# Softplus in the delta preparation: the logarithm gets its own buffer and a masking stage on the vector engine between the scalar and GpSimd stages

A Trainium2 kernel in raw Bass, reviewed for correctness before it was run.

## The reference

~~~python
import numpy as np
import jax
import jax.numpy as jnp
def _softmax(x, axis=-1):
    return jax.nn.softmax(x, axis=axis)
def _gelu(x):
    return jax.nn.gelu(x, approximate=True)
def _silu(x):
    return jax.nn.silu(x)
def _sigmoid(x):
    return jax.nn.sigmoid(x)
def _layernorm(x, axis=-1, eps=1e-05):
    m = jnp.mean(x, axis=axis, keepdims=True)
    v = jnp.var(x, axis=axis, keepdims=True)
    return (x - m) / jnp.sqrt(v + eps)
def _scatter_add(tgt, idx, src, axis=0):
    return tgt.at[idx].add(src)
def _segment_sum(src, seg, n):
    return jax.ops.segment_sum(src, seg, n)
kernel_name = 'mk_seq_postln_d1_jaxref_r4_2cc779'
def setup_inputs(seed: int=0):
    np.random.seed(seed)
    _w = jnp.asarray
    def _L0_attn_setup():
        import jax, jax.numpy as jnp
        import numpy as np
        D_MODEL = 256
        D_STATE = 16
        D_CONV = 4
        D_INNER = 2 * D_MODEL
        DT_RANK = (D_MODEL + 15) // 16
        BATCH, SEQLEN = (2, 256)
        def _forward(hidden_states, in_proj_w, conv_w, conv_b, x_proj_w, dt_proj_w, dt_proj_b, A_log, D, out_proj_w):
            B, L, _ = hidden_states.shape
            xz = hidden_states @ in_proj_w.T
            x, z = jnp.split(xz, 2, axis=-1)
            xc = jnp.transpose(x, (0, 2, 1))
            xc = jax.lax.conv_general_dilated(xc, conv_w, window_strides=(1,), padding=[(D_CONV - 1, 0)], feature_group_count=D_INNER, dimension_numbers=('NCH', 'OIH', 'NCH')) + conv_b[None, :, None]
            xc = jax.nn.silu(xc)
            u = jnp.transpose(xc, (0, 2, 1)).astype(jnp.float32)
            x_dbl = u @ x_proj_w.T
            dt_low, Bp, Cp = jnp.split(x_dbl, [DT_RANK, DT_RANK + D_STATE], axis=-1)
            dt = dt_low @ dt_proj_w.T + dt_proj_b
            delta = jax.nn.softplus(dt + dt_proj_b)
            A = -jnp.exp(A_log.astype(jnp.float32))
            dA = jnp.exp(jnp.einsum('bld,dn->lbdn', delta, A))
            dBu = jnp.einsum('bld,bln,bld->lbdn', delta, Bp.astype(jnp.float32), u)
            C_t = jnp.transpose(Cp.astype(jnp.float32), (1, 0, 2))
            def step(state, inp):
                a, b, c = inp
                state = a * state + b
                y = jnp.einsum('bdn,bn->bd', state, c)
                return (state, y)
            x0 = jnp.zeros((B, D_INNER, D_STATE), jnp.float32)
            _, ys = jax.lax.scan(step, x0, (dA, dBu, C_t))
            y = jnp.transpose(ys, (1, 0, 2))
            y = y + u * D.astype(jnp.float32)
            y = y * jax.nn.silu(z.astype(jnp.float32))
            y = y.astype(hidden_states.dtype)
            return y @ out_proj_w.T
        key = jax.random.key(seed)
        ks = jax.random.split(key, 8)
        s = lambda k, shape, scale=0.02: jax.random.normal(k, shape, jnp.float32) * scale
        return {'hidden_states': jax.random.normal(ks[0], (BATCH, SEQLEN, D_MODEL), jnp.float32), 'in_proj_w': s(ks[1], (2 * D_INNER, D_MODEL)), 'conv_w': s(ks[2], (D_INNER, 1, D_CONV), 0.3), 'conv_b': jnp.zeros((D_INNER,), jnp.float32), 'x_proj_w': s(ks[3], (DT_RANK + 2 * D_STATE, D_INNER)), 'dt_proj_w': s(ks[4], (D_INNER, DT_RANK), 0.1), 'dt_proj_b': jax.random.uniform(ks[5], (D_INNER,), jnp.float32, minval=-5.0, maxval=-2.0), 'A_log': jnp.log(jnp.broadcast_to(jnp.arange(1, D_STATE + 1, dtype=jnp.float32), (D_INNER, D_STATE))), 'D': jnp.ones((D_INNER,), jnp.float32), 'out_proj_w': s(ks[6], (D_MODEL, D_INNER))}
    _L0_attn_in = _L0_attn_setup()
    def _L0_ffn_setup():
        import jax, jax.numpy as jnp
        import numpy as np
        B, S, D = (4, 512, 256)
        N_EXPERTS, EXPERT_SIZE = (16, 64)
        WIDTH = N_EXPERTS * EXPERT_SIZE
        key = jax.random.key(seed)
        k_x, k_w1, k_w2, k_g = jax.random.split(key, 4)
        x = jax.random.normal(k_x, (B, S, D), dtype=jnp.float32)
        w1 = jax.random.normal(k_w1, (D, WIDTH), dtype=jnp.float32) / np.sqrt(D).astype(np.float32)
        b1 = jnp.zeros((WIDTH,), dtype=jnp.float32)
        w2 = jax.random.normal(k_w2, (WIDTH, D), dtype=jnp.float32) / np.sqrt(WIDTH).astype(np.float32)
        b2 = jnp.zeros((D,), dtype=jnp.float32)
        return {'x': x, 'w1': w1, 'b1': b1, 'w2': w2, 'b2': b2}
    _L0_ffn_in = _L0_ffn_setup()
    _d = {'L0_attn_hidden_states': _L0_attn_in['hidden_states'], 'L0_attn_in_proj_w': _L0_attn_in['in_proj_w'], 'L0_attn_conv_w': _L0_attn_in['conv_w'], 'L0_attn_conv_b': _L0_attn_in['conv_b'], 'L0_attn_x_proj_w': _L0_attn_in['x_proj_w'], 'L0_attn_dt_proj_w': _L0_attn_in['dt_proj_w'], 'L0_attn_dt_proj_b': _L0_attn_in['dt_proj_b'], 'L0_attn_A_log': _L0_attn_in['A_log'], 'L0_attn_D': _L0_attn_in['D'], 'L0_attn_out_proj_w': _L0_attn_in['out_proj_w'], 'L0_ffn_w1': _L0_ffn_in['w1'], 'L0_ffn_b1': _L0_ffn_in['b1'], 'L0_ffn_w2': _L0_ffn_in['w2'], 'L0_ffn_b2': _L0_ffn_in['b2']}
    _x0 = _d['L0_attn_hidden_states']
    _d['L0_attn_hidden_states'] = jax.random.normal(jax.random.fold_in(jax.random.key(seed), 1), (4, 1024, 256), dtype=_x0.dtype)
    del _x0
    return _d
def reference(L0_attn_hidden_states, L0_attn_in_proj_w, L0_attn_conv_w, L0_attn_conv_b, L0_attn_x_proj_w, L0_attn_dt_proj_w, L0_attn_dt_proj_b, L0_attn_A_log, L0_attn_D, L0_attn_out_proj_w, L0_ffn_w1, L0_ffn_b1, L0_ffn_w2, L0_ffn_b2):
    def _L0_attn_ref(hidden_states, in_proj_w, conv_w, conv_b, x_proj_w, dt_proj_w, dt_proj_b, A_log, D, out_proj_w):
        import jax, jax.numpy as jnp
        import numpy as np
        D_MODEL = 256
        D_STATE = 16
        D_CONV = 4
        D_INNER = 2 * D_MODEL
        DT_RANK = (D_MODEL + 15) // 16
        BATCH, SEQLEN = (2, 256)
        def _forward(hidden_states, in_proj_w, conv_w, conv_b, x_proj_w, dt_proj_w, dt_proj_b, A_log, D, out_proj_w):
            B, L, _ = hidden_states.shape
            xz = hidden_states @ in_proj_w.T
            x, z = jnp.split(xz, 2, axis=-1)
            xc = jnp.transpose(x, (0, 2, 1))
            xc = jax.lax.conv_general_dilated(xc, conv_w, window_strides=(1,), padding=[(D_CONV - 1, 0)], feature_group_count=D_INNER, dimension_numbers=('NCH', 'OIH', 'NCH')) + conv_b[None, :, None]
            xc = jax.nn.silu(xc)
            u = jnp.transpose(xc, (0, 2, 1)).astype(jnp.float32)
            x_dbl = u @ x_proj_w.T
            dt_low, Bp, Cp = jnp.split(x_dbl, [DT_RANK, DT_RANK + D_STATE], axis=-1)
            dt = dt_low @ dt_proj_w.T + dt_proj_b
            delta = jax.nn.softplus(dt + dt_proj_b)
            A = -jnp.exp(A_log.astype(jnp.float32))
            dA = jnp.exp(jnp.einsum('bld,dn->lbdn', delta, A))
            dBu = jnp.einsum('bld,bln,bld->lbdn', delta, Bp.astype(jnp.float32), u)
            C_t = jnp.transpose(Cp.astype(jnp.float32), (1, 0, 2))
            def step(state, inp):
                a, b, c = inp
                state = a * state + b
                y = jnp.einsum('bdn,bn->bd', state, c)
                return (state, y)
            x0 = jnp.zeros((B, D_INNER, D_STATE), jnp.float32)
            _, ys = jax.lax.scan(step, x0, (dA, dBu, C_t))
            y = jnp.transpose(ys, (1, 0, 2))
            y = y + u * D.astype(jnp.float32)
            y = y * jax.nn.silu(z.astype(jnp.float32))
            y = y.astype(hidden_states.dtype)
            return y @ out_proj_w.T
        return _forward(hidden_states, in_proj_w, conv_w, conv_b, x_proj_w, dt_proj_w, dt_proj_b, A_log, D, out_proj_w)
    def _L0_ffn_ref(x, w1, b1, w2, b2):
        import jax, jax.numpy as jnp
        import numpy as np
        B, S, D = (4, 512, 256)
        N_EXPERTS, EXPERT_SIZE = (16, 64)
        WIDTH = N_EXPERTS * EXPERT_SIZE
        h = jax.nn.relu(jnp.einsum('bsd,dw->bsw', x, w1) + b1)
        return jnp.einsum('bsw,wd->bsd', h, w2) + b2
    x = L0_attn_hidden_states
    x = _layernorm(x + _L0_attn_ref(x, L0_attn_in_proj_w, L0_attn_conv_w, L0_attn_conv_b, L0_attn_x_proj_w, L0_attn_dt_proj_w, L0_attn_dt_proj_b, L0_attn_A_log, L0_attn_D, L0_attn_out_proj_w), axis=-1)
    x = _layernorm(x + _L0_ffn_ref(x, L0_ffn_w1, L0_ffn_b1, L0_ffn_w2, L0_ffn_b2), axis=-1)
    return x
_drawn_inputs = setup_inputs
def setup_inputs(seed=0):
    import zlib
    import numpy as np
    out = dict(_drawn_inputs(seed))
    spreads = {'L0_attn_conv_b': (0.0, 0.8),
     'L0_attn_D': (1.0, 0.6),
     'L0_ffn_b1': (0.0, 0.1),
     'L0_ffn_b2': (0.0, 0.1)}
    factors = {'L0_attn_in_proj_w': 6.111,
     'L0_attn_conv_w': 6.415,
     'L0_attn_x_proj_w': 8.0,
     'L0_attn_dt_proj_w': 8.0,
     'L0_attn_dt_proj_b': 8.0,
     'L0_attn_A_log': 8.0,
     'L0_attn_out_proj_w': 5.717}
    for name, (base, spread) in spreads.items():
        noise = np.random.default_rng([zlib.crc32(name.encode()), seed]).standard_normal(out[name].shape)
        drawn = base * np.exp(spread * noise) if base else spread * noise
        out[name] = jnp.asarray(drawn.astype(out[name].dtype))
    for name, factor in factors.items():
        out[name] = (out[name] * factor).astype(out[name].dtype)
    return out
~~~

## The kernel before

This version passed the check below.

~~~python
import numpy as np
import concourse.bass as bass
from concourse import mybir
from contextlib import ExitStack
F32 = mybir.dt.float32
ALU = mybir.AluOpType
ACT = mybir.ActivationFunctionType
P = 128
BATCH, SEQ, DM = 4, 1024, 256
DI, NS, RK, TAPS = 512, 16, 16, 4
FW = 1024
L = 512
UNITS = BATCH * SEQ // L
KT = DI // P
MT = DM // P
LT = L // P
WT = FW // P
XR = RK + 2 * NS
PW = 2 * P
QS = NS * KT
EPS = 1e-5
HALO = TAPS - 1
B_RING, DB_RING = 4, 4
X_AT = 0
XD_AT, CT_AT, DT_AT = 6, 7, 8
LN_AT, DELTA_AT, DU_AT = 12, 13, 14
UD_AT = 12
Z_AT = 14
Y_AT = (1, 8)
O_AT = (2, 9)
T_AT = (4, 11)
F1A_AT = (5, 12)
F1B_AT = (6, 13)
F2_AT = (7, 14)
N2_AT = (8, 15)
def build(nc, x_d, xT_d, winT_d, convw_d, convb_d, xpT_d, dtT_d, dtb_d, alog_d, dskip_d, woT_d, w1_d, b1_d, w2_d,
          b2_d, out_d):
    bscr_d = nc.dram_tensor("b_rows", [UNITS, NS, L], F32, kind="Internal").ap()
    x_rows = x_d.rearrange("b (h q t p) m -> (b h) q p t m", h=SEQ // L, t=2, p=P)
    out_rows = out_d.rearrange("b (h q t p) m -> (b h) q p t m", h=SEQ // L, t=2, p=P)
    xT_cols = xT_d.rearrange("(c p) l -> p c l", p=P)
    ctx = ExitStack()
    with ctx:
        def sb(name, shape):
            return ctx.enter_context(nc.sbuf_tensor(name, shape, F32))
        def ps(name, shape):
            return ctx.enter_context(nc.psum_tensor(name, shape, F32))
        def sem(name):
            return ctx.enter_context(nc.semaphore(name))
        winT = sb("winT", [P, MT, 2 * DI])
        xpT = sb("xpT", [P, KT, XR])
        dtT = sb("dtT", [RK + 1, DI])
        woT = sb("woT", [P, KT, DM])
        w1 = sb("w1", [P, MT, FW])
        w2 = sb("w2", [P, WT, DM])
        b1 = sb("b1", [P, WT])
        b2 = sb("b2", [P, DM])
        convw = sb("convw", [P, KT, TAPS])
        convb = sb("convb", [P, KT])
        A = sb("A", [P, KT, NS])
        dskip = sb("dskip", [P, KT])
        ident = sb("ident", [P, P])
        diagD = sb("diagD", [P, KT, P])
        one = sb("one", [P, 1])
        mhalf = sb("mhalf", [P, 2])
        xT = sb("xT", [P, MT, L])
        xs = sb("xs", [P, KT, HALO + L])
        cv = sb("cv", [P, 2, L])
        sg = sb("sg", [P, 2, L])
        u = sb("u", [P, KT, L])
        xd = sb("xd", [XR, L])
        dtl = sb("dtl", [RK + 1, L])
        sp_t = sb("sp_t", [P, KT, L])
        sp_w = sb("sp_w", [P, 2, L])
        delta = sb("delta", [P, 2, KT, L])
        du = sb("du", [P, 2, KT, L])
        ct = sb("ct", [P, 2, LT, NS])
        bbc = sb("bbc", [P, B_RING, L])
        dbu = sb("dbu", [P, DB_RING, L])
        h = sb("h", [P, 2, KT, L])
        state = sb("state", [P, QS])
        acc = sb("acc", [P, 2, LT, DI])
        zg = sb("zg", [P, 2, KT, PW])
        xTz = sb("xTz", [P, 2, MT, PW])
        xres = sb("xres", [P, 2, 2, DM])
        r1 = sb("r1", [P, 2, DM])
        x1 = sb("x1", [P, 2, DM])
        x1b = sb("x1b", [P, 2, DM])
        x1T = sb("x1T", [P, MT, PW])
        hid = sb("hid", [P, WT, PW])
        r2 = sb("r2", [P, 2, DM])
        y2 = sb("y2", [P, 2, 2, DM])
        st1 = sb("st1", [P, 2, 6])
        mv1 = sb("mv1", [P, 2, 2])
        rs1 = sb("rs1", [P, 2])
        st2 = sb("st2", [P, 2, 6])
        mv2 = sb("mv2", [P, 2, 2])
        rs2 = sb("rs2", [P, 2])
        dA = [ps(f"dA{i}", [P, L]) for i in range(2)]
        hT = [ps(f"hT{i}", [P, DI]) for i in range(2)]
        pp = ps("pp", [P, 2, L])
        po = ps("po", [P, 1024])
        s_load = sem("s_load")
        s_const = sem("s_const")
        s_a = sem("s_a")
        s_chain = sem("s_chain")
        s_ach = sem("s_ach")
        s_xt = sem("s_xt")
        s_x = sem("s_x")
        s_halo = sem("s_halo")
        s_xs = sem("s_xs")
        s_c = sem("s_c")
        s_s = sem("s_s")
        s_u = sem("s_u")
        s_xd = sem("s_xd")
        s_xdc = sem("s_xdc")
        s_bs = sem("s_bs")
        s_ctp = sem("s_ctp")
        s_ct = sem("s_ct")
        s_dt = sem("s_dt")
        s_sp = sem("s_sp")
        s_spv = sem("s_spv")
        s_delta = sem("s_delta")
        s_du = sem("s_du")
        s_udp = sem("s_udp")
        s_ud = sem("s_ud")
        s_b = [sem(f"s_b{i}") for i in range(B_RING)]
        s_da = sem("s_da")
        s_db = sem("s_db")
        s_scan = sem("s_scan")
        s_save = sem("s_save")
        s_ht = sem("s_ht")
        s_acc = sem("s_acc")
        s_xz = [sem(f"s_xz{i}") for i in range(2)]
        s_xr = [sem(f"s_xr{i}") for i in range(2)]
        s_z = sem("s_z")
        s_ln = sem("s_ln")
        s_half = sem("s_half")
        s_var1 = sem("s_var1")
        s_rs1 = sem("s_rs1")
        s_var2 = sem("s_var2")
        s_rs2 = sem("s_rs2")
        s_zs = sem("s_zs")
        s_zg = sem("s_zg")
        s_yt = sem("s_yt")
        s_yg = sem("s_yg")
        s_o = sem("s_o")
        s_r1 = sem("s_r1")
        s_x1 = sem("s_x1")
        s_x1b = sem("s_x1b")
        s_tp = sem("s_tp")
        s_x1T = sem("s_x1T")
        s_f1 = sem("s_f1")
        s_hid = sem("s_hid")
        s_f2 = sem("s_f2")
        s_r2 = sem("s_r2")
        s_y2 = sem("s_y2")
        s_out = [sem(f"s_out{i}") for i in range(2)]
        def has_main(s):
            return 0 <= s < UNITS
        def has_prep(s):
            return s + 1 < UNITS
        def has_post(s):
            return s >= 1
        block = ctx.enter_context(nc.Block())
        LOADS = 13
        @block.sync
        def _(sp):
            sp.dma_start(winT[:], winT_d.rearrange("(c p) n -> p c n", p=P)).then_inc(s_load, 16)
            sp.dma_start(xT[:], xT_cols[:, :, 0:L]).then_inc(s_xt, 16)
            sp.dma_start(convw[:], convw_d.rearrange("(k p) a t -> p k (a t)", p=P)).then_inc(s_load, 16)
            sp.dma_start(convb[:], convb_d).then_inc(s_load, 16)
            sp.dma_start(dskip[:], dskip_d).then_inc(s_load, 16)
            sp.dma_start(A[:], alog_d.rearrange("(k p) n -> p k n", p=P)).then_inc(s_load, 16)
            sp.dma_start(xpT[:], xpT_d.rearrange("(k p) n -> p k n", p=P)).then_inc(s_load, 16)
            sp.dma_start(dtT[0:RK, :], dtT_d).then_inc(s_load, 16)
            sp.dma_start(dtT[RK:RK + 1, :], dtb_d.rearrange("(a n) -> a n", a=1)).then_inc(s_load, 16)
            sp.dma_start(woT[:], woT_d.rearrange("(k p) n -> p k n", p=P)).then_inc(s_load, 16)
            sp.dma_start(w1[:], w1_d.rearrange("(c p) n -> p c n", p=P)).then_inc(s_load, 16)
            sp.dma_start(b1[:], b1_d).then_inc(s_load, 16)
            sp.dma_start(w2[:], w2_d.rearrange("(w p) n -> p w n", p=P)).then_inc(s_load, 16)
            sp.dma_start(b2[:], b2_d.rearrange("(a n) -> a n", a=1).broadcast_to([P, DM])).then_inc(s_load, 16)
            def load_b(t):
                g, n = divmod(t, NS)
                if t >= B_RING:
                    sp.wait_ge(s_db, KT * (t - B_RING + 1))
                if n == 0:
                    sp.wait_ge(s_bs, 16 * (g + 1))
                sp.dma_start(bbc[:, t % B_RING, :], bscr_d[g, n:n + 1, :].broadcast_to([P, L])).then_inc(
                    s_b[t % B_RING], 16)
            for s in range(-1, UNITS + 1):
                for n in range(NS):
                    ahead = NS * s + n + B_RING - 1
                    if has_prep(s):
                        v = s + 1
                        if n == X_AT + KT and v + 1 < UNITS:
                            sp.wait_ge(s_x, KT * (v + 1))
                            sp.dma_start(xT[:], xT_cols[:, :, (v + 1) * L:(v + 2) * L]).then_inc(s_xt, 16)
                        if n == CT_AT:
                            sp.wait_ge(s_xdc, 2 * (v + 1))
                            sp.dma_start(bscr_d[v], xd[RK:RK + NS, :]).then_inc(s_bs, 16)
                    if 0 <= ahead < UNITS * NS and (s < UNITS):
                        load_b(ahead)
                    if has_main(s) and n in (Z_AT - 2, Z_AT - 1):
                        p = n - (Z_AT - 2)
                        if s >= 1:
                            sp.wait_ge(s_z, 2 * (s - 1) + p + 1)
                        at = s * L + p * PW
                        sp.dma_start(xTz[:, p], xT_cols[:, :, at:at + PW]).then_inc(s_xz[p], 16)
                        if s >= 1:
                            sp.wait_ge(s_r1, 2 * (s - 1) + p + 1)
                        sp.dma_start(xres[:, p], x_rows[s, p]).then_inc(s_xr[p], 16)
                    if has_post(s) and n in N2_AT:
                        p = N2_AT.index(n)
                        sp.wait_ge(s_y2, 2 * (2 * (s - 1) + p + 1))
                        sp.dma_start(out_rows[s - 1, p], y2[:, p]).then_inc(s_out[p], 16)
            for p in range(2):
                sp.wait_ge(s_out[p], 16 * UNITS)
        @block.gpsimd
        def _(gp):
            nc.gpsimd.memset(ident[:], 0.0).then_inc(s_a, 1)
            nc.gpsimd.memset(dtl[:], 2.0).then_inc(s_const, 1)
            nc.gpsimd.memset(one[:], 1.0).then_inc(s_const, 1)
            nc.gpsimd.memset(mhalf[:], -0.5).then_inc(s_const, 1)
            gp.wait_ge(s_a, 1)
            nc.gpsimd.affine_select(out=ident[:], in_=ident[:], compare_op=ALU.not_equal, fill=1.0, base=0,
                                    pattern=[[-1, P]], channel_multiplier=1).then_inc(s_const, 1)
            for s in range(-1, UNITS + 1):
                for n in range(NS):
                    for k in range(KT):
                        if has_main(s):
                            i = QS * s + KT * n + k
                            t = NS * s + n
                            if k == 0:
                                gp.wait_ge(s_b[t % B_RING], 16 * (t // B_RING + 1))
                            if n == 0:
                                gp.wait_ge(s_du, KT * s + k + 1)
                            if i >= DB_RING:
                                gp.wait_ge(s_scan, i - DB_RING + 1)
                            nc.gpsimd.tensor_tensor(dbu[:, i % DB_RING, :], du[:, s % 2, k, :],
                                                    bbc[:, t % B_RING, :], ALU.mult).then_inc(s_db, 1)
                        if has_prep(s):
                            v = s + 1
                            if n == DELTA_AT:
                                if k == 0:
                                    gp.wait_ge(s_ln, v + 1)
                                nc.gpsimd.tensor_tensor(delta[:, v % 2, k, :], delta[:, v % 2, k, :], sp_t[:, k, :],
                                                        ALU.add).then_inc(s_delta, 1)
                            if n == DU_AT:
                                gp.wait_ge(s_delta, KT * v + k + 1)
                                nc.gpsimd.tensor_tensor(du[:, v % 2, k, :], delta[:, v % 2, k, :], u[:, k, :],
                                                        ALU.mult).then_inc(s_du, 1)
                        if has_post(s) and k == 3 and n in O_AT:
                            gp.wait_ge(s_var1, 2 * (s - 1) + O_AT.index(n) + 1)
                            nc.gpsimd.tensor_tensor(rs1[:], rs1[:], mhalf[:], ALU.pow).then_inc(s_rs1, 1)
                        if has_post(s) and k == 1 and n in N2_AT:
                            gp.wait_ge(s_var2, 2 * (s - 1) + N2_AT.index(n) + 1)
                            nc.gpsimd.tensor_tensor(rs2[:], rs2[:], mhalf[:], ALU.pow).then_inc(s_rs2, 1)
                        if has_post(s) and k == 1 and n in T_AT:
                            p = T_AT.index(n)
                            q = 2 * (s - 1) + p
                            gp.wait_ge(s_x1, 2 * (q + 1))
                            if q >= 1:
                                gp.wait_ge(s_r2, q)
                            if q == 0:
                                gp.wait_ge(s_load, 16 * LOADS)
                            nc.gpsimd.tensor_tensor(x1b[:], x1[:], b2[:].unsqueeze(1).broadcast_to([P, 2, DM]),
                                                    ALU.add).then_inc(s_x1b, 1)
        @block.scalar
        def _(act):
            own = [0]
            def link(ins):
                own[0] += 1
                ins.then_inc(s_ach, 1)
                act.wait_ge(s_ach, own[0])
            act.wait_ge(s_load, 16 * LOADS)
            act.wait_ge(s_const, 4)
            act.wait_ge(s_half, 2)
            link(nc.scalar.activation(A[:], A[:], ACT.Exp))
            link(nc.scalar.activation(A[:], A[:], ACT.Copy, scale=-1.0))
            for s in range(-1, UNITS + 1):
                v = s + 1
                for n in range(NS):
                    for k in range(KT):
                        if has_main(s):
                            i = QS * s + KT * n + k
                            if n == 0:
                                act.wait_ge(s_delta, KT * s + k + 1)
                            if i >= 2:
                                act.wait_ge(s_scan, i - 1)
                            nc.scalar.activation(dA[i % 2][:, :], delta[:, s % 2, k, :], ACT.Exp,
                                                 scale=A[:, k, n:n + 1]).then_inc(s_da, 1)
                        if has_prep(s) and X_AT <= n < X_AT + KT:
                            c = n - X_AT
                            if k == 0:
                                act.wait_ge(s_x, KT * v + c + 1)
                                act.wait_ge(s_halo, v + 1)
                                nc.scalar.activation(xs[:, c, HALO:], pp[:, c % 2, :], ACT.Copy).then_inc(s_xs, 1)
                            if k == 1:
                                if KT * v + c >= 2:
                                    act.wait_ge(s_u, KT * v + c - 1)
                                nc.scalar.activation(cv[:, c % 2, :], pp[:, c % 2, :], ACT.Identity,
                                                     bias=convb[:, c:c + 1],
                                                     scale=convw[:, c, HALO:TAPS]).then_inc(s_xs, 1)
                            if k == 3:
                                act.wait_ge(s_c, KT * v + c + 1)
                                nc.scalar.activation(sg[:, c % 2, :], cv[:, c % 2, :], ACT.Tanh).then_inc(s_s, 1)
                        if has_prep(s) and n == XD_AT and k == 2:
                            act.wait_ge(s_xd, v + 1)
                            if v >= 1:
                                act.wait_ge(s_bs, 16 * v)
                            nc.scalar.activation(xd[:, :], pp[0:XR, 0, :], ACT.Copy).then_inc(s_xdc, 1)
                            nc.scalar.activation(dtl[0:RK, :], pp[0:RK, 0, :], ACT.Copy).then_inc(s_xdc, 1)
                        if has_prep(s) and n == CT_AT and k == 2:
                            act.wait_ge(s_ctp, v + 1)
                            nc.scalar.activation(
                                ct[:, v % 2], pp[:, 1, 0:LT * XR].rearrange("p (t r) -> p t r", r=XR)[:, :, RK + NS:XR],
                                ACT.Copy).then_inc(s_ct, 1)
                        if has_prep(s) and DT_AT <= n < DT_AT + KT and k == 1:
                            c = n - DT_AT
                            m = KT * v + c
                            act.wait_ge(s_dt, m + 1)
                            if v:
                                act.wait_ge(s_delta, KT * v)
                            if m >= 2:
                                act.wait_ge(s_spv, 2 * (m - 1))
                            link(nc.scalar.activation(sp_t[:, c, :], pp[:, c % 2, :], ACT.Abs))
                            link(nc.scalar.activation(sp_t[:, c, :], sp_t[:, c, :], ACT.Exp, scale=-1.0))
                            nc.scalar.activation(sp_w[:, c % 2, :], sp_t[:, c, :], ACT.Identity,
                                                 bias=one[:, 0:1]).then_inc(s_sp, 1)
                        if has_prep(s) and n == LN_AT and k == 2:
                            act.wait_ge(s_spv, 2 * KT * (v + 1))
                            nc.scalar.activation(sp_t[:], sp_t[:], ACT.Ln, bias=one[:, 0:1]).then_inc(s_ln, 1)
                        if has_prep(s) and n in (UD_AT, UD_AT + 1) and k in (1, 3):
                            t = 2 * (n - UD_AT) + (k == 3)
                            act.wait_ge(s_udp, LT * v + t + 1)
                            if v >= 2:
                                act.wait_ge(s_yt, 2 * (v - 1))
                            nc.scalar.activation(acc[:, v % 2, t, :], pp[:, t % 2, :], ACT.Copy).then_inc(s_ud, 1)
                        if has_main(s) and n in (Z_AT, Z_AT + 1) and k == 2:
                            p = n - Z_AT
                            act.wait_ge(s_z, 2 * s + p + 1)
                            if s >= 1:
                                act.wait_ge(s_o, 2 * (s - 1) + p + 1)
                            nc.scalar.activation(zg[:, p].rearrange("p k l -> p (k l)"),
                                                 pp[:, :, :].rearrange("p a l -> p (a l)"), ACT.Tanh,
                                                 scale=0.5).then_inc(s_zs, 1)
                        if has_post(s):
                            w = s - 1
                            if n in T_AT and k == 2:
                                q = 2 * w + T_AT.index(n)
                                act.wait_ge(s_tp, q + 1)
                                nc.scalar.activation(x1T[:], po[:, 0:MT * PW].rearrange("p (c l) -> p c l", c=MT),
                                                     ACT.Copy).then_inc(s_x1T, 1)
                            for half, at in enumerate((F1A_AT, F1B_AT)):
                                if n in at and k >= 2:
                                    q = 2 * w + at.index(n)
                                    act.wait_ge(s_f1, 2 * q + half + 1)
                                    for a in (2 * (k - 2), 2 * (k - 2) + 1):
                                        t = 4 * half + a
                                        nc.scalar.activation(hid[:, t, :], po[:, a * PW:(a + 1) * PW], ACT.Relu,
                                                             bias=b1[:, t:t + 1]).then_inc(s_hid, 1)
        @block.vector
        def _(dve):
            own = [0]
            def link(ins):
                own[0] += 1
                ins.then_inc(s_chain, 1)
                dve.wait_ge(s_chain, own[0])
            def accumulate(g, n, t):
                j = QS * g + LT * n + t
                dve.wait_ge(s_ht, j + 1)
                if n == 0:
                    dve.wait_ge(s_ud, LT * g + t + 1)
                    dve.wait_ge(s_ct, g + 1)
                else:
                    dve.wait_ge(s_acc, j - LT + 1)
                nc.vector.scalar_tensor_tensor(out=acc[:, g % 2, t, :], in0=hT[j % 2][:, :],
                                               scalar=ct[:, g % 2, t, n:n + 1], in1=acc[:, g % 2, t, :],
                                               op0=ALU.mult, op1=ALU.add).then_inc(s_acc, 1)
            def row_moments(src, stats, mv, rs, s_var):
                nc.vector.bn_stats(stats[:, 0, :], src[:, 0, :])
                link(nc.vector.bn_stats(stats[:, 1, :], src[:, 1, :]))
                nc.vector.bn_aggr(mv[:, 0, :], stats[:, 0, :])
                link(nc.vector.bn_aggr(mv[:, 1, :], stats[:, 1, :]))
                nc.vector.tensor_scalar(rs[:], mv[:, :, 1], EPS, None, ALU.add).then_inc(s_var, 1)
            def normalize(out, src, mv, rs, s_out):
                for t in range(2):
                    nc.vector.tensor_scalar(out[:, t, :], src[:, t, :], mv[:, t, 0:1], rs[:, t:t + 1],
                                            ALU.subtract, ALU.mult).then_inc(s_out, 1)
            dve.wait_ge(s_load, 16 * LOADS)
            dve.wait_ge(s_const, 4)
            nc.vector.tensor_scalar(convw[:], convw[:], 0.5, None, ALU.mult).then_inc(s_half, 1)
            nc.vector.tensor_scalar(convb[:], convb[:], 0.5, None, ALU.mult).then_inc(s_half, 1)
            nc.vector.tensor_scalar(woT[:], woT[:], 0.5, None, ALU.mult).then_inc(s_half, 1)
            dve.wait_ge(s_half, 3)
            for k in range(KT):
                nc.vector.tensor_scalar(diagD[:, k, :], ident[:], dskip[:, k:k + 1], None, ALU.mult).then_inc(s_const, 1)
            for s in range(-1, UNITS + 1):
                v = s + 1
                if has_prep(s):
                    if v % 2 == 0:
                        if v:
                            dve.wait_ge(s_c, KT * v)
                        nc.vector.memset(xs[:, :, 0:HALO], 0.0).then_inc(s_halo, 1)
                    else:
                        dve.wait_ge(s_xs, 2 * KT * v)
                        nc.vector.tensor_copy(xs[:, :, 0:HALO], xs[:, :, L:L + HALO]).then_inc(s_halo, 1)
                for n in range(NS):
                    for k in range(KT):
                        if has_main(s):
                            i = QS * s + KT * n + k
                            dve.wait_ge(s_da, i + 1)
                            dve.wait_ge(s_db, i + 1)
                            if QS * s + KT * n >= 2 * KT:
                                dve.wait_ge(s_ht, QS * s + KT * (n - 1))
                            first = s % 2 == 0
                            if not first:
                                dve.wait_ge(s_save, NS * (s // 2) + n + 1)
                            nc.vector.tensor_tensor_scan(h[:, n % 2, k, :], dA[i % 2][:, :], dbu[:, i % DB_RING, :],
                                                         0.0 if first else state[:, KT * n + k:KT * n + k + 1],
                                                         ALU.mult, ALU.add).then_inc(s_scan, 1)
                        m, g = (n - 1, s) if n else (NS - 1, s - 1)
                        if has_main(g):
                            if k == 0 and g % 2 == 0:
                                dve.wait_ge(s_scan, QS * g + KT * (m + 1))
                                nc.vector.tensor_copy(state[:, KT * m:KT * (m + 1)].unsqueeze(2),
                                                      h[:, m % 2, :, L - 1:L]).then_inc(s_save, 1)
                            accumulate(g, m, k)
                        if has_prep(s) and X_AT <= n < X_AT + KT and k == 2:
                            c = n - X_AT
                            dve.wait_ge(s_xs, 2 * (KT * v + c + 1))
                            dve.wait_ge(s_halo, v + 1)
                            for j in range(1, TAPS):
                                tap = (nc.vector.scalar_tensor_tensor(
                                    out=cv[:, c % 2, :], in0=xs[:, c, HALO - j:HALO - j + L],
                                    scalar=convw[:, c, HALO - j:TAPS - j], in1=cv[:, c % 2, :],
                                    op0=ALU.mult, op1=ALU.add))
                                if j < HALO:
                                    link(tap)
                            tap.then_inc(s_c, 1)
                        if has_prep(s) and X_AT < n <= X_AT + KT and k == 1:
                            c = n - 1 - X_AT
                            dve.wait_ge(s_s, KT * v + c + 1)
                            if v:
                                dve.wait_ge(s_udp, LT * v)
                            nc.vector.scalar_tensor_tensor(out=u[:, c, :], in0=sg[:, c % 2, :], scalar=1.0,
                                                           in1=cv[:, c % 2, :], op0=ALU.add,
                                                           op1=ALU.mult).then_inc(s_u, 1)
                        if has_prep(s) and DT_AT <= n < DT_AT + KT and k == 2:
                            c = n - DT_AT
                            m1 = KT * v + c
                            dve.wait_ge(s_sp, m1 + 1)
                            nc.vector.scalar_tensor_tensor(out=sp_w[:, c % 2, :], in0=sp_w[:, c % 2, :], scalar=1.0,
                                                           in1=sp_t[:, c, :], op0=ALU.subtract,
                                                           op1=ALU.subtract).then_inc(s_spv, 1)
                            dve.wait_ge(s_spv, 2 * m1 + 1)
                            nc.vector.scalar_tensor_tensor(out=delta[:, v % 2, c, :], in0=pp[:, c % 2, :], scalar=0.0,
                                                           in1=sp_w[:, c % 2, :], op0=ALU.max,
                                                           op1=ALU.subtract).then_inc(s_spv, 1)
                        if has_main(s) and n in (Z_AT, Z_AT + 1) and k == 3:
                            p = n - Z_AT
                            dve.wait_ge(s_zs, 2 * s + p + 1)
                            nc.vector.scalar_tensor_tensor(
                                out=zg[:, p].rearrange("p k l -> p (k l)"), in0=zg[:, p].rearrange("p k l -> p (k l)"),
                                scalar=1.0, in1=pp[:, :, :].rearrange("p a l -> p (a l)"), op0=ALU.add,
                                op1=ALU.mult).then_inc(s_zg, 1)
                        if has_post(s):
                            w = s - 1
                            if n in Y_AT and k == 3:
                                p = Y_AT.index(n)
                                q = 2 * w + p
                                dve.wait_ge(s_yt, q + 1)
                                dve.wait_ge(s_zg, q + 1)
                                nc.vector.tensor_tensor(zg[:, p].rearrange("p k l -> p (k l)"), po[:, :],
                                                        zg[:, p].rearrange("p k l -> p (k l)"),
                                                        ALU.mult).then_inc(s_yg, 1)
                            if n in O_AT and k == 2:
                                p = O_AT.index(n)
                                q = 2 * w + p
                                dve.wait_ge(s_o, q + 1)
                                dve.wait_ge(s_xr[p], 16 * (w + 1))
                                nc.vector.tensor_tensor(r1[:].rearrange("p t m -> p (t m)"), po[:, 0:2 * DM],
                                                        xres[:, p].rearrange("p t m -> p (t m)"),
                                                        ALU.add).then_inc(s_r1, 1)
                                dve.wait_ge(s_r1, q + 1)
                                row_moments(r1, st1, mv1, rs1, s_var1)
                            if n - 1 in O_AT and k == 1:
                                q = 2 * w + O_AT.index(n - 1)
                                dve.wait_ge(s_rs1, q + 1)
                                if q >= 1:
                                    dve.wait_ge(s_x1b, q)
                                normalize(x1, r1, mv1, rs1, s_x1)
                            if n in N2_AT and k == 0:
                                q = 2 * w + N2_AT.index(n)
                                dve.wait_ge(s_f2, q + 1)
                                dve.wait_ge(s_x1b, q + 1)
                                nc.vector.tensor_tensor(r2[:].rearrange("p t m -> p (t m)"), po[:, 0:2 * DM],
                                                        x1b[:].rearrange("p t m -> p (t m)"),
                                                        ALU.add).then_inc(s_r2, 1)
                                dve.wait_ge(s_r2, q + 1)
                                row_moments(r2, st2, mv2, rs2, s_var2)
                            if n in N2_AT and k == 3:
                                p = N2_AT.index(n)
                                dve.wait_ge(s_rs2, 2 * w + p + 1)
                                if w >= 1:
                                    dve.wait_ge(s_out[p], 16 * w)
                                normalize(y2[:, p], r2, mv2, rs2, s_y2)
        @block.tensor
        def _(pe):
            def mm(out, lhsT, rhs, start=True, stop=True):
                return nc.tensor.matmul(out, lhsT, rhs, start=start, stop=stop)
            pe.wait_ge(s_load, 16 * LOADS)
            pe.wait_ge(s_const, 4 + KT)
            pe.wait_ge(s_half, 3)
            for s in range(-1, UNITS + 1):
                v = s + 1
                for n in range(NS):
                    for k in range(KT):
                        g, m = (s, n - 1) if n else (s - 1, NS - 1)
                        if has_main(g):
                            t = k
                            j = QS * g + LT * m + t
                            pe.wait_ge(s_scan, QS * g + KT * (m + 1))
                            if j >= 2:
                                pe.wait_ge(s_acc, j - 1)
                            for c in range(KT):
                                last = nc.tensor.transpose(hT[j % 2][:, c * P:(c + 1) * P],
                                                           h[:, m % 2, c, t * P:(t + 1) * P], ident[:])
                            last.then_inc(s_ht, 1)
                        if has_prep(s) and X_AT <= n < X_AT + KT and k == 0:
                            c = n - X_AT
                            if c == 0:
                                pe.wait_ge(s_xt, 16 * (v + 1))
                                if s >= 1:
                                    pe.wait_ge(s_zg, 2 * s)
                                if v:
                                    pe.wait_ge(s_ud, LT * v)
                            if c >= 2:
                                pe.wait_ge(s_xs, 2 * (KT * v + c - 1))
                            for a in range(MT):
                                last = mm(pp[:, c % 2, :], winT[:, a, c * P:(c + 1) * P], xT[:, a, :],
                                          a == 0, a == MT - 1)
                            last.then_inc(s_x, 1)
                        if has_prep(s) and n == XD_AT and k == 0:
                            pe.wait_ge(s_u, KT * (v + 1))
                            pe.wait_ge(s_xs, 2 * KT * (v + 1))
                            for c in range(KT):
                                last = mm(pp[0:XR, 0, :], xpT[:, c, :], u[:, c, :], c == 0, c == KT - 1)
                            last.then_inc(s_xd, 1)
                        if has_prep(s) and n == CT_AT and k == 0:
                            pe.wait_ge(s_xdc, 2 * (v + 1))
                            for t in range(LT):
                                last = nc.tensor.transpose(pp[:, 1, t * XR:(t + 1) * XR], xd[:, t * P:(t + 1) * P],
                                                           ident[0:XR, 0:XR])
                            last.then_inc(s_ctp, 1)
                        if has_prep(s) and DT_AT <= n < DT_AT + KT and k == 0:
                            c = n - DT_AT
                            if c == 1:
                                pe.wait_ge(s_ct, v + 1)
                            if c >= 2:
                                pe.wait_ge(s_spv, 2 * (KT * v + c - 1))
                            mm(pp[:, c % 2, :], dtT[:, c * P:(c + 1) * P], dtl[:, :]).then_inc(s_dt, 1)
                        if has_prep(s) and n in (UD_AT, UD_AT + 1) and k in (0, 2):
                            t = 2 * (n - UD_AT) + (k == 2)
                            if t < 2:
                                pe.wait_ge(s_spv, 2 * (KT * v + KT - 1 + t))
                            else:
                                pe.wait_ge(s_ud, LT * v + t - 1)
                            for c in range(KT):
                                last = mm(pp[:, t % 2, c * P:(c + 1) * P], u[:, c, t * P:(t + 1) * P], diagD[:, c, :])
                            last.then_inc(s_udp, 1)
                        if has_main(s) and n in (Z_AT, Z_AT + 1) and k == 0:
                            p = n - Z_AT
                            pe.wait_ge(s_xz[p], 16 * (s + 1))
                            if p:
                                pe.wait_ge(s_zg, 2 * s + 1)
                            elif has_prep(s):
                                pe.wait_ge(s_ud, LT * (v + 1))
                            for c in range(KT):
                                for a in range(MT):
                                    last = mm(pp[:, c // 2, (c % 2) * PW:(c % 2 + 1) * PW],
                                              winT[:, a, DI + c * P:DI + (c + 1) * P], xTz[:, p, a, :],
                                              a == 0, a == MT - 1)
                            last.then_inc(s_z, 1)
                        if has_post(s):
                            w = s - 1
                            if n in Y_AT and k == 1:
                                p = Y_AT.index(n)
                                q = 2 * w + p
                                pe.wait_ge(s_acc, QS * (w + 1))
                                if q:
                                    pe.wait_ge(s_r2, q)
                                for c in range(KT):
                                    for t in range(2):
                                        last = nc.tensor.transpose(po[:, c * PW + t * P:c * PW + (t + 1) * P],
                                                                   acc[:, w % 2, 2 * p + t, c * P:(c + 1) * P],
                                                                   ident[:])
                                last.then_inc(s_yt, 1)
                            if n in O_AT and k == 0:
                                p = O_AT.index(n)
                                q = 2 * w + p
                                pe.wait_ge(s_yg, q + 1)
                                for t in range(2):
                                    for c in range(KT):
                                        last = mm(po[:, t * DM:(t + 1) * DM], zg[:, p, c, t * P:(t + 1) * P],
                                                  woT[:, c, :], c == 0, c == KT - 1)
                                last.then_inc(s_o, 1)
                            if n in T_AT and k == 0:
                                q = 2 * w + T_AT.index(n)
                                pe.wait_ge(s_x1, 2 * (q + 1))
                                for a in range(MT):
                                    for t in range(2):
                                        last = nc.tensor.transpose(po[:, a * PW + t * P:a * PW + (t + 1) * P],
                                                                   x1[:, t, a * P:(a + 1) * P], ident[:])
                                last.then_inc(s_tp, 1)
                            for half, at in enumerate((F1A_AT, F1B_AT)):
                                if n in at and k == 0:
                                    q = 2 * w + at.index(n)
                                    if half == 0:
                                        pe.wait_ge(s_x1T, q + 1)
                                    else:
                                        pe.wait_ge(s_hid, WT * q + WT // 2)
                                    for a in range(WT // 2):
                                        t = WT // 2 * half + a
                                        for c in range(MT):
                                            last = mm(po[:, a * PW:(a + 1) * PW], w1[:, c, t * P:(t + 1) * P],
                                                      x1T[:, c, :], c == 0, c == MT - 1)
                                    last.then_inc(s_f1, 1)
                            if n in F2_AT and k == 0:
                                q = 2 * w + F2_AT.index(n)
                                pe.wait_ge(s_hid, WT * (q + 1))
                                for t in range(2):
                                    for a in range(WT):
                                        last = mm(po[:, t * DM:(t + 1) * DM], hid[:, a, t * P:(t + 1) * P],
                                                  w2[:, a, :], a == 0, a == WT - 1)
                                last.then_inc(s_f2, 1)
def kernel(**inputs):
    import concourse.bacc as bacc
    from concourse.bass_utils import run_bass_kernel_spmd
    get = {name: np.asarray(a) for name, a in inputs.items()}
    x = get["L0_attn_hidden_states"]
    arrays = {
        "x": x,
        "xT": x.reshape(BATCH * SEQ, DM).T,
        "winT": get["L0_attn_in_proj_w"].T,
        "conv_w": get["L0_attn_conv_w"],
        "conv_b": get["L0_attn_conv_b"],
        "xpT": get["L0_attn_x_proj_w"].T,
        "dtT": get["L0_attn_dt_proj_w"].T,
        "dt_b": get["L0_attn_dt_proj_b"],
        "A_log": get["L0_attn_A_log"],
        "D": get["L0_attn_D"],
        "woT": get["L0_attn_out_proj_w"].T,
        "w1": get["L0_ffn_w1"],
        "b1": get["L0_ffn_b1"],
        "w2": get["L0_ffn_w2"],
        "b2": get["L0_ffn_b2"],
    }
    for name in ("conv_b", "D", "b1"):
        arrays[name] = arrays[name].reshape(-1, P).T
    arrays = {f"in_{name}": np.ascontiguousarray(a) for name, a in arrays.items()}
    nc = bacc.Bacc("TRN2", target_bir_lowering=False, num_devices=1)
    args = [nc.dram_tensor(name, a.shape, mybir.dt.from_np(a.dtype), kind="ExternalInput").ap()
            for name, a in arrays.items()]
    out = nc.dram_tensor("out", x.shape, F32, kind="ExternalOutput").ap()
    build(nc, *args, out)
    r = run_bass_kernel_spmd(nc, [arrays], core_ids=[0])
    return r.results[0]["out"]
~~~

## The change

The softplus is built as relu(x) plus log(1+t), with t = exp(-|x|) and a correction for the rounding of 1+t. Where t is at most 2^-24 the sum rounds to exactly 1, so the logarithm should contribute nothing, and the correction alone carries t. The change keeps t intact by writing the logarithm into a new tile `sp_l`. The vector engine then zeroes `sp_l` where t is not above 2^-24, and GpSimd adds the masked value into delta, so a small error of the Ln table near 1 cannot swamp tiny deltas that are later multiplied by very large A.

~~~diff
--- before.py
+++ after.py
@@ -70,8 +70,9 @@
         u = sb("u", [P, KT, L])
         xd = sb("xd", [XR, L])
         dtl = sb("dtl", [RK + 1, L])
         sp_t = sb("sp_t", [P, KT, L])
+        sp_l = sb("sp_l", [P, KT, L])
         sp_w = sb("sp_w", [P, 2, L])
         delta = sb("delta", [P, 2, KT, L])
         du = sb("du", [P, 2, KT, L])
         ct = sb("ct", [P, 2, LT, NS])
@@ -134,8 +135,9 @@
         s_xz = [sem(f"s_xz{i}") for i in range(2)]
         s_xr = [sem(f"s_xr{i}") for i in range(2)]
         s_z = sem("s_z")
         s_ln = sem("s_ln")
+        s_lnm = sem("s_lnm")
         s_half = sem("s_half")
         s_var1 = sem("s_var1")
         s_rs1 = sem("s_rs1")
         s_var2 = sem("s_var2")
@@ -241,11 +243,10 @@
                                                     bbc[:, t % B_RING, :], ALU.mult).then_inc(s_db, 1)
                         if has_prep(s):
                             v = s + 1
                             if n == DELTA_AT:
-                                if k == 0:
-                                    gp.wait_ge(s_ln, v + 1)
-                                nc.gpsimd.tensor_tensor(delta[:, v % 2, k, :], delta[:, v % 2, k, :], sp_t[:, k, :],
+                                gp.wait_ge(s_lnm, KT * v + k + 1)
+                                nc.gpsimd.tensor_tensor(delta[:, v % 2, k, :], delta[:, v % 2, k, :], sp_l[:, k, :],
                                                         ALU.add).then_inc(s_delta, 1)
                             if n == DU_AT:
                                 gp.wait_ge(s_delta, KT * v + k + 1)
                                 nc.gpsimd.tensor_tensor(du[:, v % 2, k, :], delta[:, v % 2, k, :], u[:, k, :],
@@ -329,9 +330,9 @@
                             nc.scalar.activation(sp_w[:, c % 2, :], sp_t[:, c, :], ACT.Identity,
                                                  bias=one[:, 0:1]).then_inc(s_sp, 1)
                         if has_prep(s) and n == LN_AT and k == 2:
                             act.wait_ge(s_spv, 2 * KT * (v + 1))
-                            nc.scalar.activation(sp_t[:], sp_t[:], ACT.Ln, bias=one[:, 0:1]).then_inc(s_ln, 1)
+                            nc.scalar.activation(sp_l[:], sp_t[:], ACT.Ln, bias=one[:, 0:1]).then_inc(s_ln, 1)
                         if has_prep(s) and n in (UD_AT, UD_AT + 1) and k in (1, 3):
                             t = 2 * (n - UD_AT) + (k == 3)
                             act.wait_ge(s_udp, LT * v + t + 1)
                             if v >= 2:
@@ -457,8 +458,14 @@
                             dve.wait_ge(s_spv, 2 * m1 + 1)
                             nc.vector.scalar_tensor_tensor(out=delta[:, v % 2, c, :], in0=pp[:, c % 2, :], scalar=0.0,
                                                            in1=sp_w[:, c % 2, :], op0=ALU.max,
                                                            op1=ALU.subtract).then_inc(s_spv, 1)
+                        if has_prep(s) and n == DELTA_AT:
+                            if k == 0:
+                                dve.wait_ge(s_ln, v + 1)
+                            nc.vector.scalar_tensor_tensor(out=sp_l[:, k, :], in0=sp_t[:, k, :], scalar=2.0 ** -24,
+                                                           in1=sp_l[:, k, :], op0=ALU.is_gt,
+                                                           op1=ALU.mult).then_inc(s_lnm, 1)
                         if has_main(s) and n in (Z_AT, Z_AT + 1) and k == 3:
                             p = n - Z_AT
                             dve.wait_ge(s_zs, 2 * s + p + 1)
                             nc.vector.scalar_tensor_tensor(
~~~

## The check

The check is the build for the chip, then a run in the instruction-level simulator with its race detector on. The run must end, and the outputs must be finite and agree with the reference within bounds. The ways it can end:

A. it passes
B. a data race: two accesses to the same memory (SBUF, PSUM or DRAM) that nothing orders, a PSUM bank conflict among them
C. a semaphore race: a wait that different increments can meet, or an increment or clear that is not ordered with a wait and can change what the wait sees
D. deadlock or hang: instructions wait on each other for ever, whether the build finds the cycle, the simulator stops, or the run times out
E. NaN or inf turns up in an output or on the way
F. wrong values: finite, but they differ from the reference by more than the check allows
G. a read of memory that was never written or still holds another tile's data, or an access out of bounds
H. the build refuses the kernel: no space, an operand or instruction that the hardware rules do not allow, or a check of the builder such as low-precision accumulation
I. the chip stops the program with an error

## The review, before the run

**SBUF space.** This is the place that deserves the least trust. `sp_l` is `[P, KT, L]` fp32, or 8192 bytes per partition. Summing every `sb(...)` line gives 202316 bytes before and 210508 after.
- The largest items are `delta`, `du`, `h` and `acc` at 16384 each, and `xs` at 8240.
- The Trainium skill's SBUF page gives 224 KiB less 16 KiB of descriptor scratch, which is 212992.
- Rounding the small tiles up to 32 or 64 bytes adds about 200 to 500 bytes. It still fits, with roughly 2 KiB left.
- One more semaphore brings the total to 63, against the 256 on the core, of which some are reserved.

**`sp_l`, write to read.** Ln on the scalar engine writes it and increments `s_ln`. The vector engine waits `dve.wait_ge(s_ln, v + 1)` at k = 0, before the first mask, and rewrites each slice in place. It increments `s_lnm` once per k, four per unit. GpSimd waits `gp.wait_ge(s_lnm, KT * v + k + 1)` before reading slice k. Only the vector engine increments `s_lnm`, in order, so each count names one slice.

**`sp_l`, reuse.** Ln for the next unit overwrites a single-buffered tile. Earlier in the scalar stream, from `DT_AT` on, stands `if v: act.wait_ge(s_delta, KT * v)`. All four GpSimd adds of unit v-1 are therefore finished. Each add waited for its mask, so the vector accesses are finished too.

**`sp_t`.** The vector engine now reads it later, at `n == DELTA_AT`. The next writer is the Abs of the next unit, behind the same `s_delta` wait. The chain mask, `s_lnm`, add, `s_delta`, Abs closes the hazard. Ln and the mask read finished Exp output, because both Abs and Exp are wrapped in `link`.

**`delta`.** GpSimd no longer waits on `s_ln` directly, and that wait also covered the vector engine's relu writes through `s_spv`. The mask follows those writes in the vector stream, and it waits on an Ln that itself waited `s_spv >= 2 * KT * (v + 1)`. `s_lnm` therefore still orders the add after them.

**Deadlock.** A new GpSimd-to-vector coupling appears at n = 13.
- The vector engine at (13, 0) needs Ln, issued by the scalar engine at (12, 2). That needs scans only through (12, 0) and the `s_spv` counts from n = 8 to 11, all earlier in the vector stream.
- Ln precedes the Relu work at (12, 2), so that work cannot block it.
- GpSimd add (13, k) needs mask (13, k), which follows scan (13, k). That scan needs GpSimd multiply (13, k), issued before the add.
- Scan (13, k+1) needs multiply (13, k+1), which follows add (13, k), which needs mask (13, k). The order always moves forward.
- Accumulate (13, k) needs the tensor engine's transposes at (13, k). Its F1B matmuls at (13, 0) wait for `s_hid` from scalar work at (12, 2) and (12, 3), which also lies earlier.
- For s = -1 there is no main work, and counts start at `s_ln >= 1` and `s_lnm >= 1`. The last prep is s = 6, v = 7, where `s_lnm` ends at 32.

**Operand rules.** `scalar_tensor_tensor` is used with two SBUF inputs, both starting at partition 0, all fp32, with an immediate scalar. `is_gt` yields 1 or 0, then multiplies. Input and output coincide element for element.

**Numerics.** For t <= 2^-24, fp32 1+t rounds to 1, the tie included. The logarithm is then 0 and masking changes nothing correct; the correction yields +t. For t just above, 1+t rounds to 1+2^-23, the logarithm is kept, and the correction subtracts the rounding error as before. t lies in [0, 1], so Ln sees [1, 2]; it is finite and 0 times it is safe. 2^-24 is exact in fp32. Large A (up to 16^8) makes small delta errors matter, but the mask can only remove a spurious contribution.

**Uninitialised reads.** Ln writes all of `sp_l[:]` before any mask or add reads it.

PSUM use is unchanged; no bank gains a reader or writer.

Chances: A 0.89, B 0.03, C 0.01, D 0.02, E 0.005, F 0.015, G 0.005, H 0.02, I 0.005.

Forecast: A.

## The result

The version passed the check.

## Which parts matter

Each of these was run through the same check:

- the change without its part at lines 245 to 247 (from `if k == 0:`) of the kernel before: gave wrong values ("output 0 (4, 1024, 256): relative error 5.136e-02 (under 2e-2 is asked for); farthest at (2, 349, 42): 0.14231379330158234 for 2.0496087074279785")
- the change without its part at lines 333 to 333 (from `nc.scalar.activation(sp_t[:], sp_t[:], ACT.Ln, bias=one[:, 0:1]).then_`) of the kernel before: read memory that it had not written, or went out of bounds ("RuntimeError: Attempt to read data for sbuf tensor sp_l (id: 30) accessed memory that's uninitialized")
- the change without its part at lines 461 to 461 (from `if has_main(s) and n in (Z_AT, Z_AT + 1) and k == 3:`) of the kernel before: deadlocked ("DeadlockException: Deadlock detected! / simulate(): machine quiescent with 38 timeline(s) still parked — deadlock: /   core 0 I-1957: parked on SemWait { wait: SyncWait { sync_type: semaphore, id: 120, ant_name: Some("s_delta"), wait_mode: sem_ge_imm, wait_value: Some(1), wait_reg: None }, receive_overhead_ns: 8 }")

## Why

The pass rests on a chain across three engines. Each link added or moved by the change has an order in the code, and runs with one part removed show three parts of the change to be needed.

**`sp_l` from Ln to mask to add.** The scalar engine writes all of it with `nc.scalar.activation(sp_l[:], sp_t[:], ACT.Ln, bias=one[:, 0:1]).then_inc(s_ln, 1)`. The vector engine waits `dve.wait_ge(s_ln, v + 1)` at k = 0. One wait covers all four slices, because one Ln fills them all. Each mask increments `s_lnm`, and GpSimd waits `gp.wait_ge(s_lnm, KT * v + k + 1)` before it reads slice k. With UNITS = 8 the masks run for v = 0 to 7, four each, so `s_lnm` ends at 32, which is also the last wait.

With the Ln line left as it was, Ln still went into `sp_t` and nothing filled `sp_l`. The run stopped with "Attempt to read data for sbuf tensor sp_l (id: 30) accessed memory that's uninitialized".

**The operand of the add.** Ln no longer overwrites `sp_t`, so `sp_t` now holds t = exp(-|x|) until the next unit's Abs. The vector engine leaves relu(x) - ((w - 1) - t) in `delta`, where w is the rounded 1 + t. Adding ln(w) completes softplus.

With the GpSimd lines left as they were, t was added in place of ln(w). At x = 0 that gives 1 where 0.693 is right. The run gave wrong values, relative error 5.136e-02. That run restored the old wait and the old operand together. The wrong sum follows from the operand; the run does not test the new wait alone.

**The increments of `s_lnm`.** With the vector part left out, nothing raises `s_lnm`. In code order GpSimd comes first: in trip s = -1, at n = 13, k = 0, it waits for `s_lnm` to reach 1, before the add that would raise `s_delta`. Later in code order, in trip s = 0, n = 0, k = 0, the scalar engine waits `act.wait_ge(s_delta, KT * s + k + 1)`, which is 1. The message shows an instruction parked on `s_delta` with `wait_value: Some(1)`, which fits this wait, though it does not print the engine. The cause is a missing increment rather than a ring of waits.

**Reuse of the single buffers.** `sp_t` is read later than before, by the mask at `DELTA_AT`, and `sp_l` has only one copy. The next unit's Abs, and so its Ln after it, stands behind `act.wait_ge(s_delta, KT * v)`. `s_delta` reaches that count only after all four adds of each earlier unit, each behind its own mask. A wait in GpSimd that did not follow the mask would weaken this chain; that slip alone was not run.

**`delta` itself.** The old direct wait on `s_ln` also ordered the add after the vector engine's write of `delta`. The mask follows that write in the vector stream, and Ln waits `s_spv` at `2 * KT * (v + 1)`, so `s_lnm` still carries the order.

**Space.** The declared tiles come to 210508 bytes per partition. The Trainium skill's SBUF page gives about 208 KiB usable, or 212992 bytes. The build accepted it.

**What is not settled.** No run shows that the mask improves any number. The version before passed without it. Where t is at most 2^-24, w is exactly 1, and an exact logarithm is already 0. A run with `sp_l` added unmasked, with the waits kept sound, was not run. The size of the error in the passing run is not given.

## On a chip

The simulator pass does not show what the chip's Ln table returns at exactly 1 or just above it. That value decides whether the mask changes anything and how large the error is just over the 2^-24 threshold. This rests on the Trainium skill's ScalarE activation page, which says results come from piecewise cubic tables and are not fp32-exact; that page prints no error bound for Ln.

## The review in hindsight

The forecast was right. The deciding step was the pairing of `s_ln`, `s_lnm` and `s_delta`: each count of `s_lnm` was tied to one slice, and both single buffers were shown to be held by the scalar engine's wait `if v: act.wait_ge(s_delta, KT * v)`. Its sum for SBUF, 210508 bytes, is correct against the declared shapes.

The deadlock walk has a small gap. It says of the Ln at (12, 2): "That needs scans only through (12, 0) and the `s_spv` counts from n = 8 to 11". The scalar stream has other waits ahead of Ln, among them `act.wait_ge(s_udp, LT * v + t + 1)` and, from v = 2, `act.wait_ge(s_yt, 2 * (v - 1))` at (12, 1). The tensor engine's work for these comes no later than (12, 0), and the vector work it depends on all comes before n = 13, so the conclusion stands.

The remark that the mask "can only remove a spurious contribution" is sound arithmetic, but no run shows that such a contribution existed.

## What to carry to other kernels

When a stage is inserted between a producer and a consumer, check three things together: the new buffer is filled by the producer, the consumer reads the new buffer, and the new stage raises the semaphore the consumer waits for. Here, undoing the part that held each of these gave, in turn, an uninitialised read, wrong values and a deadlock; the second run also restored the old wait, and the third left out the whole stage. When the consumer stops waiting on the old semaphore, list what else that wait ordered, and show that the new one still covers it.
